# A change to a kernel

A Trainium2 kernel in raw Bass. Each change is traced through the code before it is run; then its result is given, and at the end why.

## The inputs

From the reference program:

~~~python
kernel_name = 'mk_conv_preact_d1_conv_nchw256_r4_664ca6'
_drawn_inputs = setup_inputs
def setup_inputs(seed: int=0):
    np.random.seed(seed)
    _w = jnp.asarray
    def _rec_inputs():
        import jax
        import jax.numpy as jnp
        _gk = jax.random.key(seed)
        x = -0.0003929 + 0.9999 * jax.random.normal(jax.random.fold_in(_gk, 1), (16, 64, 16, 16), jnp.float32)
        return x
    x = _rec_inputs()
    def _L0_conv_setup():
        import jax, jax.numpy as jnp
        import numpy as np
        HEADS = 8
        DIM_HEAD = 16
        DIM = 64
        HIDDEN = HEADS * DIM_HEAD
        EPS = 1e-05
        def group_norm(x, w, b, groups, eps=EPS):
            B, C, H, W = x.shape
            xg = x.reshape(B, groups, C // groups, H, W)
            mu = xg.mean(axis=(2, 3, 4), keepdims=True)
            var = xg.var(axis=(2, 3, 4), keepdims=True)
            xg = (xg - mu) * jax.lax.rsqrt(var + eps)
            x = xg.reshape(B, C, H, W)
            return x * w[None, :, None, None] + b[None, :, None, None]
        key = jax.random.key(seed)
        ks = jax.random.split(key, 4)
        B, H, W = (16, 16, 16)
        x = jax.random.normal(ks[0], (B, DIM, H, W), dtype=jnp.float32)
        qkv_w = jax.random.normal(ks[1], (3 * HIDDEN, DIM), dtype=jnp.float32) * 0.02
        qkv_b = jnp.zeros((3 * HIDDEN,), dtype=jnp.float32)
        out_w = jax.random.normal(ks[2], (DIM, HIDDEN), dtype=jnp.float32) * 0.02
        out_b = jnp.zeros((DIM,), dtype=jnp.float32)
        gn1_w = jnp.ones((DIM,), dtype=jnp.float32)
        gn1_b = jnp.zeros((DIM,), dtype=jnp.float32)
        gn2_w = jnp.ones((DIM,), dtype=jnp.float32)
        gn2_b = jnp.zeros((DIM,), dtype=jnp.float32)
        return {'x': x, 'gn1_w': gn1_w, 'gn1_b': gn1_b, 'qkv_w': qkv_w, 'qkv_b': qkv_b, 'out_w': out_w, 'out_b': out_b, 'gn2_w': gn2_w, 'gn2_b': gn2_b}
    _L0_conv_all = _L0_conv_setup()
    _L0_conv_in = {k: v for k, v in _L0_conv_all.items() if k in ('gn1_w', 'gn1_b', 'qkv_w', 'qkv_b', 'out_w', 'out_b', 'gn2_w', 'gn2_b')}
    del _L0_conv_all
    return {'x': x, 'L0_conv_gn1_w': _L0_conv_in['gn1_w'], 'L0_conv_gn1_b': _L0_conv_in['gn1_b'], 'L0_conv_qkv_w': _L0_conv_in['qkv_w'], 'L0_conv_qkv_b': _L0_conv_in['qkv_b'], 'L0_conv_out_w': _L0_conv_in['out_w'], 'L0_conv_out_b': _L0_conv_in['out_b'], 'L0_conv_gn2_w': _L0_conv_in['gn2_w'], 'L0_conv_gn2_b': _L0_conv_in['gn2_b']}
def setup_inputs(seed=0):
    import zlib
    import numpy as np
    out = dict(_drawn_inputs(seed))
    spreads = {'L0_conv_gn1_w': (1.0, 0.6),
     'L0_conv_gn1_b': (0.0, 0.507),
     'L0_conv_qkv_b': (0.0, 0.1),
     'L0_conv_out_b': (0.0, 0.1),
     'L0_conv_gn2_w': (1.0, 0.2),
     'L0_conv_gn2_b': (0.0, 0.1)}
    factors = {'L0_conv_qkv_w': 3.233}
    for name, (base, spread) in spreads.items():
        noise = np.random.default_rng([zlib.crc32(name.encode()), seed]).standard_normal(out[name].shape)
        drawn = base * np.exp(spread * noise) if base else spread * noise
        out[name] = jnp.asarray(drawn.astype(out[name].dtype))
    for name, factor in factors.items():
        out[name] = (out[name] * factor).astype(out[name].dtype)
    return out
~~~

## The kernel

This version passes the check below. Parts that the changes do not touch are left out, as marked.

~~~python
import numpy as np
import concourse.bass as bass
import concourse.mybir as mybir
from contextlib import ExitStack
F32 = mybir.dt.float32
F32R = mybir.dt.float32r
ALU = mybir.AluOpType
ACT = mybir.ActivationFunctionType
AX = mybir.AxisListType
IMAGES, CHANNELS, SIDE = 16, 64, 16
PIX = SIDE * SIDE
HEADS, DIM = 8, 16
HIDDEN = HEADS * DIM
PAIRS = IMAGES // 2
P = 2 * CHANNELS
CHUNKS = PIX // 128
BLOCKS = 2 * CHUNKS
GROUPS = 32
# ... lines 19 to 26 stand in the diff
def attention_kernel(nc, x, params, weights, b_qkv, matrices, out):
    ctx = ExitStack()
    with ctx:
        def sb(name, shape, dt=F32):
            return ctx.enter_context(nc.sbuf_tensor(name, shape, dt))
        def sem(name):
            return ctx.enter_context(nc.semaphore(name))
        x_sb = sb("x_sb", [P, PAIRS, PIX])
        par_avg = sb("par_avg", [P, PARAMS + P])
        par, avg_group = par_avg[:, 0:PARAMS], par_avg[:, PARAMS:PARAMS + P]
        mats = sb("mats", [P, MATRICES, P])
        w_all = sb("w_all", [P, 3 * HIDDEN + CHANNELS])
# ... lines 39 to 47 stand in the diff
        dev2 = sb("dev2", [P, PAIRS])
        gvar = sb("gvar", [P, PAIRS])
        pow_in = sb("pow_in", [P, PAIRS, 2])
# ... lines 51 to 58 left out
        xn = sb("xn", [P, 2, PIX])
        split = sb("split", [P, 2, 2, PIX], F32R)
        xt = sb("xt", [P, 2, 2, PIX], F32R)
        kmx = sb("kmx", [128, BLOCKS * HEADS])
        ek = sb("ek", [128, 2, BLOCKS * HIDDEN])
# ... lines 64 to 66 left out
        ks = sb("ks", [128, 2, BLOCKS * HEADS])
# ... lines 68 to 81 left out
        obc = sb("obc", [P, 1])
# ... lines 83 to 87 left out
        def bank(name, shape):
            return ctx.enter_context(nc.psum_tensor(name, shape, F32))
        kv_ps = [bank(f"kv_ps{u}", [128, BLOCKS, 2, HEADS, DIM]) for u in range(2)]
        q_ps = bank("q_ps", [128, 2, PIX])
        c_ps = bank("c_ps", [128, 512])
        o_ps = [bank(f"o_ps{u}", [128, 512]) for u in range(2)]
# ... lines 94 to 100 stand in the diff
        w_step = sem("w_step")
        w_ready = sem("w_ready")
        b_step = sem("b_step")
        b_ready = sem("b_ready")
        obc_done, obc_ready = sem("obc_done"), sem("obc_ready")
        xstat_ready, xmv_ready, gavg_done = sem("xstat_ready"), sem("xmv_ready"), sem("gavg_done")
# ... lines 107 to 115 stand in the diff
        qmax_ready, qexp_ready, rq_ready = sem("qmax_ready"), sem("qexp_ready"), sem("rq_ready")
        ctx_done, ctxm_ready, fold_done, fold_ready = (
            sem("ctx_done"), sem("ctxm_ready"), sem("fold_done"), sem("fold_ready"))
        out_done, ostat_ready, omv_ready = sem("out_done"), sem("ostat_ready"), sem("omv_ready")
        cen_done, cdev_ready, msq_ready = sem("cen_done"), sem("cdev_ready"), sem("msq_ready")
        var_done, ve_ready, gn2_step, gn2_ready = (
            sem("var_done"), sem("ve_ready"), sem("gn2_step"), sem("gn2_ready"))
        tm_ready = sem("tm_ready")
        tt_ready, res_ready = sem("tt_ready"), sem("res_ready")
        stored = [sem(f"stored{u}") for u in range(2)]
        def at(j, u, lag):
            return 2 * j + u + lag, (u + lag) % 2, j + (u + lag) // 2
        def rows(image):
# ... lines 129 to 134 stand in the diff
        def run_pipeline(eng, step, first, steady, last):
            a, b = steady if LOOPS else (last + 1, last + 1)
            for i in range(first, a):
                step(i // 2, i % 2)
            if b > a:
                with eng.Fori(a // 2, b // 2) as j:
                    for i in (a, a + 1):
# ... lines 142 to 147 stand in the diff
        @block.sync
# ... lines 149 to 167 stand in the diff
                sp.dma_start(o_pair[p], res[:, r, :]).then_inc(stored[r], DMA)
# ... lines 169 to 196 stand in the diff
                    minus_half[:, 2 * a:2 * b].rearrange("p (a t) -> p a t", t=2),
# ... lines 198 to 206 stand in the diff
                p, r, h = at(j, u, 0)
                if not there(p):
                    return
                wait(pool, kexp_ready, p + 1)
                wait(pool, tree_step, 3 * p)
                e = ek[:, r, :].rearrange("p (g d) -> p g d", d=DIM)
                nc.gpsimd.tensor_tensor(tree[:], e[:, :, 0:8], e[:, :, 8:16], ALU.add).then_inc(tree_step, 1)
                pool.wait_ge(tree_step, 3 * p + 1)
                nc.gpsimd.tensor_tensor(tree2[:], tree[:, :, 0:4], tree[:, :, 4:8],
                                        ALU.add).then_inc(tree_step, 1)
                pool.wait_ge(tree_step, 3 * p + 2)
                wait(pool, ksum_ready, p)
                nc.gpsimd.tensor_tensor(tree3[:], tree2[:, :, 0:2], tree2[:, :, 2:4],
                                        ALU.add).then_inc(tree_step, 1)
                pool.wait_ge(tree_step, 3 * p + 3)
                wait(pool, rks_ready, p - 1)
# ... lines 223 to 229 stand in the diff
                wait(pool, tm_ready, p + 1)
                wait(pool, tt_ready, p - 1)
# ... lines 232 to 234 left out
                nc.gpsimd.tensor_tensor(coef_q[:, r:r + 1], orstd[:, r:r + 1], par[:, GN2_W:GN2_W + 1],
                                        ALU.mult).then_inc(gn2_step, 1)
                pool.wait_ge(gn2_step, 2 * p + 2)
# ... lines 238 to 282 stand in the diff
                    return
                wait(act, ksub_ready, p + 1)
                nc.scalar.activation(ek[:, r, :], ek[:, r, :], ACT.Exp).then_inc(kexp_ready, 1)
            def query_exp(j, u):
                p, r, h = at(j, u, 0)
                if not there(p):
                    return
                wait(act, qmax_ready, p + 1)
                wait(act, out_done, p - 1)
                wait(act, rq_ready, p - 1)
                for image in range(2):
                    last = nc.scalar.activation(eq[:, r, image, :], q_ps[:, image, :], ACT.Exp,
                                                bias=nqmax[:, r, image:image + 1],
# ... lines 296 to 302 stand in the diff
                wait(act, rq_ready, p + 1)
                wait(act, out_done, p - 1)
                for image in range(2):
                    last = nc.scalar.activation(fold[:, r, image, :],
                                                fold_ps[:, image * CHANNELS:(image + 1) * CHANNELS],
# ... lines 308 to 314 stand in the diff
                wait(act, res_ready, p - 1)
# ... lines 316 to 349 stand in the diff
                        nc.tensor.matmul(kv_ps[r][:, image * CHUNKS + chunk, :, :, :], ones[:, 0:128],
                                         bsplit[:, HIDDEN:3 * HIDDEN], start=(chunk == 0), stop=False,
                                         skip_group_check=True)
                    for chunk in range(CHUNKS):
                        pixels = xt[:, r, image, chunk * 128:(chunk + 1) * 128]
                        for w in (w_hi, w_lo):
                            ins = nc.tensor.matmul(kv_ps[r][:, image * CHUNKS + chunk, :, :, :], pixels,
                                                   w[:, HIDDEN:3 * HIDDEN], start=False,
                                                   stop=(chunk == CHUNKS - 1 and w is w_lo),
# ... lines 359 to 368 stand in the diff
                                 skip_group_check=True)
                for w in (w_hi, w_lo):
                    ins = nc.tensor.matmul(q_ps[:, :, :], w[:, 0:HIDDEN], xt[:, r, :, :], start=False,
                                           stop=(w is w_lo), skip_group_check=True)
                ins.then_inc(q_done, 1)
            def context(j, u):
# ... lines 375 to 379 left out
                for blk in range(BLOCKS):
                    image, chunk = divmod(blk, CHUNKS)
                    cols = slice(blk * HIDDEN, (blk + 1) * HIDDEN)
                    ins = nc.tensor.matmul(ctx_ps[:, image * HIDDEN:(image + 1) * HIDDEN],
                                           vs[:, r, cols], ek[:, r, cols],
# ... lines 385 to 391 stand in the diff
                for image in range(2):
                    ins = nc.tensor.matmul(fold_ps[:, image * CHANNELS:(image + 1) * CHANNELS],
                                           ctxm[:, image, :], wo_sb[:], start=False, stop=True,
                                           skip_group_check=True)
                ins.then_inc(fold_done, 1)
            def outputs(j, u):
                p, r, h = at(j, u, -2)
                if not there(p):
                    return
                wait(pe, fold_ready, p + 1)
                wait(pe, tt_ready, p - 1)
                for image in range(2):
                    ins = nc.tensor.matmul(o_ps[r][image * CHANNELS:(image + 1) * CHANNELS, 0:PIX],
# ... lines 405 to 411 stand in the diff
                nc.tensor.matmul(o_ps[r][:, MEAN:MEAN + 1], mats[:, CENTER, :], omv[:, r, 0:1],
                                 start=True, stop=True).then_inc(cen_done, 1)
            def variance(j, u):
                p, r, h = at(j, u, -3)
                if not there(p):
                    return
                wait(pe, msq_ready, p + 1)
# ... lines 419 to 459 stand in the diff
                                        ALU.subtract).then_inc(gn_step, 1)
                dve.wait_ge(gn_step, s + 1)
                nc.vector.tensor_tensor(dev2[:, a:b], dev[:, a:b], dev[:, a:b], ALU.mult).then_inc(gn_step, 1)
                dve.wait_ge(gn_step, s + 2)
                nc.vector.tensor_tensor(gvar[:, a:b], dev2[:, a:b], avg[:, :, 1], ALU.add).then_inc(gn_step, 1)
                dve.wait_ge(gn_step, s + 3)
# ... lines 466 to 474 stand in the diff
                nc.vector.tensor_scalar(coef_a[:, a:b], rstd[:, a:b, 1], par[:, GN1_W:GN1_W + 1], None,
                                        ALU.mult).then_inc(gn_step, 1)
                nc.vector.tensor_scalar(coef_p[:, a:b], rstd[:, a:b, 0], 1.0, None, ALU.add)
                nc.vector.tensor_tensor(mean_r[:, a:b], rstd[:, a:b, 0], avg[:, :, 0],
                                        ALU.mult).then_inc(gn_step, 1)
                dve.wait_ge(gn_step, s + 5)
                nc.vector.tensor_tensor(mean_a[:, a:b], coef_a[:, a:b], avg[:, :, 0],
                                        ALU.mult).then_inc(gn_step, 1)
# ... lines 483 to 485 left out
                nc.vector.tensor_scalar(coef_b[:, a:b], mean_a[:, a:b], -1.0, par[:, GN1_B:GN1_B + 1],
                                        ALU.mult, ALU.add).then_inc(coef_ready, 1)
            def prepare_weights():
# ... lines 489 to 497 stand in the diff
                return kv_ps[r][:, :, 1, :, :]
            def per_head(t):
                return t.rearrange("p (b g d) -> p b g d", b=BLOCKS, g=HEADS)
# ... lines 501 to 503 left out
            def key_max(j, u):
                p, r, h = at(j, u, 0)
                if not there(p):
                    return
                wait(dve, kv_done, p + 1)
                wait(dve, ksub_ready, p)
                nc.vector.tensor_reduce(kmx[:], keys_of(r), AX.X, ALU.max).then_inc(kmax_ready, 1)
            def key_shift(j, u):
                p, r, h = at(j, u, 0)
                if not there(p):
                    return
                wait(dve, kmax_ready, p + 1)
                wait(dve, ctx_done, p - 1)
                nc.vector.tensor_tensor(per_head(ek[:, r, :]), keys_of(r), spread(kmx[:]),
                                        ALU.subtract).then_inc(ksub_ready, 1)
            def query_max(j, u):
                p, r, h = at(j, u, 0)
                if not there(p):
                    return
                wait(dve, q_done, p + 1)
                nc.vector.tensor_reduce(nqmax[:, r, :], q_ps[:, :, :], AX.X, ALU.max,
                                        negate=True).then_inc(qmax_ready, 1)
            def key_norm(j, u):
                p, r, h = at(j, u, -1)
                if not there(p):
                    return
                wait(dve, ksum_ready, p + 1)
                wait(dve, vs_ready, p)
                nc.vector.reciprocal(rks[:], ks[:, r, :]).then_inc(rks_ready, 1)
            def scale_values(j, u):
                p, r, h = at(j, u, -1)
                if not there(p):
                    return
                wait(dve, rks_ready, p + 1)
                wait(dve, ctx_done, p - 1)
# ... lines 539 to 545 stand in the diff
                wait(dve, fold_ready, p - 1)
                nc.vector.reciprocal(rq[:, r, :], qs[:, r, :]).then_inc(rq_ready, 1)
                wait(dve, ctx_done, p + 1)
                wait(dve, fold_done, p)
                nc.vector.tensor_tensor(ctxm[:], ctx_ps.rearrange("p (i d) -> p i d", i=2),
# ... lines 551 to 570 stand in the diff
            def deviation(j, u):
                p, r, h = at(j, u, -3)
                if not there(p):
                    return
                wait(dve, obc_ready, 1)
                wait(dve, cen_done, p + 1)
                nc.vector.tensor_tensor(cdev[:, r:r + 1], o_ps[r][:, MEAN:MEAN + 1], obc[:],
                                        ALU.add).then_inc(cdev_ready, 1)
            def squared_deviation(j, u):
                p, r, h = at(j, u, -3)
                if not there(p):
                    return
                wait(dve, cdev_ready, p + 1)
                nc.vector.scalar_tensor_tensor(out=msq[:, r:r + 1], in0=cdev[:, r:r + 1],
                                               scalar=cdev[:, r:r + 1], in1=omv[:, r, 1:2],
                                               op0=ALU.mult, op1=ALU.add).then_inc(msq_ready, 1)
# ... lines 587 to 599 stand in the diff
                wait(dve, stored[r], DMA * h)
                nc.vector.scalar_tensor_tensor(out=res[:, r, :], in0=x_sb[:, p, :], scalar=of(coef_p, p),
                                               in1=tt[:, r, :], op0=ALU.mult,
# ... lines 603 to 634 stand in the diff
    arr = {k: np.ascontiguousarray(v) for k, v in inputs.items()}
# ... lines 636 to 639 left out
    image = (c[:, None] // CHANNELS == c[None, :] // CHANNELS) / CHANNELS
    heads = c[:, None] // DIM == c[None, :] // DIM
    matrices = np.stack([np.eye(P) - image, image, heads], axis=1).astype(np.float32)
    data = {
# ... lines 644 to 650 stand in the diff
    args = [nc.dram_tensor(n + "_dram", a.shape, mybir.dt.from_np(a.dtype), kind="ExternalInput").ap()
# ... lines 652 to 656 left out
~~~

## The check

Each version is built for the chip and then run in the instruction-level simulator with its race detector on. The run must end, and the outputs must be finite and agree with the reference within bounds. A version can fail by a data race, a semaphore race, a deadlock, NaN or inf, wrong values, a read of memory that it has not written, or a refusal by the build. The simulator fills memory that was never written with NaN and refuses most reads of bytes that still belong to an earlier tile.

## Change 1, to the kernel above

~~~diff
--- before.py
+++ after.py
@@ -19,8 +19,8 @@
 GROUP_CH = CHANNELS // GROUPS
 EPS = 1e-5
 QSCALE = DIM ** -0.5
-FIRST = 2
-LOADS = ((0, 2), (2, 5), (5, 8))
+GROUPED = ((0, 1), (1, 3), (3, 5), (5, 8))
+DIRECT = 2
 DMA = 16
 GN1_W, GN1_B, OUT_B, GN2_W, GN2_B, PARAMS = range(6)
 CENTER, AVG_IMAGE, HEAD_MASK, MATRICES = range(4)
@@ -39,9 +39,9 @@
         w_f, wo_sb = w_all[:, 0:3 * HIDDEN], w_all[:, 3 * HIDDEN:]
         w_hi = sb("w_hi", [P, 3 * HIDDEN], F32R)
         w_lo = sb("w_lo", [P, 3 * HIDDEN], F32R)
-        brow = sb("brow", [64, 3 * HIDDEN])
-        bsplit = sb("bsplit", [64, 3 * HIDDEN], F32R)
-        ones = sb("ones", [64, 512], F32R)
+        brow = sb("brow", [P, 3 * HIDDEN])
+        bsplit = sb("bsplit", [P, 3 * HIDDEN], F32R)
+        ones = sb("ones", [P, 512], F32R)
         xstat = sb("xstat", [P, PAIRS, 6])
         xmv = sb("xmv", [P, PAIRS, 2])
         dev = sb("dev", [P, PAIRS])
@@ -94,7 +94,8 @@
         MEAN, VAR = PIX, PIX + 1
         ctx_ps = c_ps[:, 0:2 * HIDDEN]
         fold_ps = c_ps[:, 2 * HIDDEN:2 * HIDDEN + 2 * CHANNELS]
-        x_in = [sem(f"x_in{n}") for n in range(len(LOADS))]
+        gavg_banks = (o_ps[0], o_ps[1]) * 2
+        x_in = [sem(f"x_in{n}") for n in range(len(GROUPED))]
         par_in, mats_in, w_in, b_in = (sem(n) for n in ("par_in", "mats_in", "w_in", "b_in"))
         b_zero = sem("b_zero")
         ones_ready = sem("ones_ready")
@@ -107,9 +108,8 @@
         gn_step, pow_ready, rstd_ready = sem("gn_step"), sem("pow_ready"), sem("rstd_ready")
         coef_ready = sem("coef_ready")
         xn_ready, hi_ready, lo_ready = sem("xn_ready"), sem("hi_ready"), sem("lo_ready")
-        xt_high = sem("xt_high")
         xt_in = [sem(f"xt_in{u}") for u in range(2)]
-        kv_done, q_done = sem("kv_done"), sem("q_done")
+        image1_done, kv_done, q_done = sem("image1_done"), sem("kv_done"), sem("q_done")
         kmax_ready, ksub_ready, kexp_ready = sem("kmax_ready"), sem("ksub_ready"), sem("kexp_ready")
         tree_step = sem("tree_step")
         ksum_ready, rks_ready, vs_ready = sem("ksum_ready"), sem("rks_ready"), sem("vs_ready")
@@ -129,6 +129,8 @@
             return slice(image * CHANNELS, (image + 1) * CHANNELS)
         def there(p):
             return not isinstance(p, int) or 0 <= p < PAIRS
+        def stacked(p):
+            return not isinstance(p, int) or DIRECT <= p < PAIRS
         def wait(eng, semaphore, value):
             if not isinstance(value, int) or value > 0:
                 eng.wait_ge(semaphore, value)
@@ -142,6 +144,8 @@
                         step(j + (i // 2 - a // 2), i % 2)
             for i in range(b, last + 1):
                 step(i // 2, i % 2)
+        def group_of(p):
+            return next(g for g, (a, b) in enumerate(GROUPED) if p < b) if isinstance(p, int) else len(GROUPED) - 1
         def of(tensor, p):
             return tensor[:, bass.ds(p, 1)]
         block = ctx.enter_context(nc.Block())
@@ -149,19 +153,22 @@
         def _(sp):
             x_pair = x.rearrange("(p b) c n -> p (b c) n", b=2)
             o_pair = out.rearrange("(p b) c n -> p (b c) n", b=2)
-            for n, (a, b) in enumerate(LOADS):
+            for n, (a, b) in enumerate(GROUPED):
                 sp.dma_start(x_sb[:, a:b, :], x_pair[a:b].rearrange("p c n -> c p n")).then_inc(x_in[n], DMA)
             def stack(j, u):
                 p, r, h = at(j, u, 2)
-                if not there(p):
-                    return
-                wait(sp, lo_ready, p + 1)
+                if not stacked(p):
+                    return
+                wait(sp, hi_ready, p - 1)
                 wait(sp, q_done, p - 1)
-                for image in range(2):
-                    sp.dma_start(xt[rows(1 - image), r, image, :].bitcast(F32),
-                                 split[rows(image), r, 1, :].bitcast(F32)).then_inc(xt_in[r], DMA)
+                for part in range(2):
+                    if part:
+                        wait(sp, lo_ready, p - 1)
+                    for image in range(2):
+                        sp.dma_start(xt[rows(part), r, image, :].bitcast(F32),
+                                     split[rows(image), r, part, :].bitcast(F32)).then_inc(xt_in[r], DMA)
             def store(j, u):
-                p, r, h = at(j, u, -4)
+                p, r, h = at(j, u, -3)
                 if not there(p):
                     return
                 wait(sp, res_ready, p + 1)
@@ -169,28 +176,16 @@
             def step(j, u):
                 stack(j, u)
                 store(j, u)
-            run_pipeline(sp, step, -2, (4, 6), PAIRS + 3)
+            run_pipeline(sp, step, 0, (4, 6), PAIRS + 2)
             for u in range(2):
                 sp.wait_ge(stored[u], DMA * PAIRS // 2)
         @block.gpsimd
         def _(pool):
             nc.gpsimd.memset(brow[:], 0.0).then_inc(b_zero, 1)
-            pool.wait_ge(b_zero, 1)
-            for row in (0, 32):
-                pool.dma_start(brow[row:row + 1, :], b_qkv).then_inc(b_in, DMA)
             nc.gpsimd.memset(minus_half[:], -0.5)
             nc.gpsimd.memset(ones[:].bitcast(F32), 1.0).then_inc(ones_ready, 1)
-            def prepare_bias():
-                pool.wait_ge(b_in, 2 * DMA)
-                nc.gpsimd.tensor_scalar(brow[:, 0:HIDDEN], brow[:, 0:HIDDEN], QSCALE, None,
-                                        ALU.mult).then_inc(b_step, 1)
-                pool.wait_ge(b_step, 1)
-                nc.gpsimd.tensor_copy(bsplit[:], brow[:]).then_inc(b_step, 1)
-                pool.wait_ge(b_step, 2)
-                nc.gpsimd.tensor_tensor(bsplit[32:33, :], brow[32:33, :], bsplit[32:33, :].bitcast(F32),
-                                        ALU.subtract).then_inc(b_ready, 1)
-                pool.wait_ge(b_ready, 1)
-            def group_rstd(g, a, b):
+            def group_rstd(g):
+                a, b = GROUPED[g]
                 pool.wait_ge(pow_ready, g + 1)
                 nc.gpsimd.tensor_tensor(
                     rstd[:, a:b, :], pow_in[:, a:b, :],
@@ -198,9 +193,9 @@
                     ALU.pow).then_inc(rstd_ready, 1)
             def low_part(j, u):
                 p, r, h = at(j, u, 2)
-                if not there(p):
-                    return
-                wait(pool, hi_ready, p + 1)
+                if not stacked(p):
+                    return
+                wait(pool, hi_ready, p - 1)
                 nc.gpsimd.tensor_tensor(split[:, r, 1, :], xn[:, r, :], split[:, r, 0, :].bitcast(F32),
                                         ALU.subtract).then_inc(lo_ready, 1)
             def key_sums(j, u):
@@ -223,7 +218,7 @@
                 nc.gpsimd.tensor_tensor(ks[:, r, :], tree3[:, :, 0], tree3[:, :, 1],
                                         ALU.add).then_inc(ksum_ready, 1)
             def gn2_coefficients(j, u):
-                p, r, h = at(j, u, -4)
+                p, r, h = at(j, u, -3)
                 if not there(p):
                     return
                 wait(pool, ve_ready, p + 1)
@@ -238,45 +233,48 @@
                 nc.gpsimd.tensor_scalar(coef_r[:, r:r + 1], tm[:, r:r + 1], coef_q[:, r:r + 1],
                                         of(rest0, p), ALU.mult, ALU.add).then_inc(gn2_ready, 1)
             def step(j, u):
+                low_part(j, u)
                 gn2_coefficients(j, u)
-                low_part(j, u)
                 key_sums(j, u)
             pool.wait_ge(par_in, DMA)
             pool.wait_ge(ones_ready, 1)
-            prepare_bias()
-            group_rstd(0, 0, FIRST)
-            low_part(-1, 0)
-            low_part(-1, 1)
-            group_rstd(1, FIRST, PAIRS)
-            run_pipeline(pool, step, 0, (4, 6), PAIRS + 3)
+            group_rstd(0)
+            group_rstd(1)
+            pool.wait_ge(w_step, 2)
+            nc.gpsimd.tensor_tensor(w_lo[:], w_f, w_hi[:].bitcast(F32), ALU.subtract).then_inc(w_ready, 1)
+            group_rstd(2)
+            step(0, 0)
+            group_rstd(3)
+            run_pipeline(pool, step, 1, (4, 6), PAIRS + 2)
         @block.scalar
         def _(act):
             act.dma_start(par_avg[:], params).then_inc(par_in, DMA)
             act.dma_start(w_all[:], weights).then_inc(w_in, DMA)
+            act.wait_ge(b_zero, 1)
+            act.dma_start(brow[0:33:32, :], b_qkv).then_inc(b_in, DMA)
             act.dma_start(mats[:], matrices).then_inc(mats_in, DMA)
             act.preload_act_table(ACT.Exp)
             def split_weights():
                 act.wait_ge(w_step, 1)
                 nc.scalar.activation(w_hi[:], w_f[:], ACT.Copy).then_inc(w_step, 1)
             def affine(j, u):
-                p, r, h = at(j, u, 2)
-                if not there(p):
-                    return
-                wait(act, coef_ready, 1 if isinstance(p, int) and p < FIRST else 2)
-                wait(act, lo_ready, p - 1)
+                p, r, h = at(j, u, 3)
+                if not there(p):
+                    return
+                wait(act, coef_ready, group_of(p) + 1)
+                if stacked(p - 2):
+                    wait(act, lo_ready, p - 3)
+                else:
+                    wait(act, q_done, p - 1)
                 nc.scalar.activation(xn[:, r, :], x_sb[:, p, :], ACT.Identity, bias=of(coef_b, p),
                                      scale=of(coef_a, p)).then_inc(xn_ready, 1)
             def high_part(j, u):
-                p, r, h = at(j, u, 2)
-                if not there(p):
+                p, r, h = at(j, u, 3)
+                if not stacked(p):
                     return
                 wait(act, xn_ready, p + 1)
-                wait(act, xt_in[r], 2 * DMA * h)
+                wait(act, xt_in[r], 4 * DMA * (h - 1))
                 nc.scalar.activation(split[:, r, 0, :], xn[:, r, :], ACT.Copy).then_inc(hi_ready, 1)
-                wait(act, q_done, p - 1)
-                for image in range(2):
-                    last = nc.scalar.activation(xt[rows(image), r, image, :], xn[rows(image), r, :], ACT.Copy)
-                last.then_inc(xt_high, 1)
             def key_exp(j, u):
                 p, r, h = at(j, u, 0)
                 if not there(p):
@@ -296,7 +294,7 @@
                                                 accum_out=qs[:, r, image:image + 1])
                 last.then_inc(qexp_ready, 1)
             def fold_copy(j, u):
-                p, r, h = at(j, u, -2)
+                p, r, h = at(j, u, -1)
                 if not there(p):
                     return
                 wait(act, fold_done, p + 1)
@@ -308,7 +306,7 @@
                                                 ACT.Copy, scale=rq[:, r, image:image + 1])
                 last.then_inc(fold_ready, 1)
             def normalise(j, u):
-                p, r, h = at(j, u, -4)
+                p, r, h = at(j, u, -3)
                 if not there(p):
                     return
                 wait(act, gn2_ready, p + 1)
@@ -316,34 +314,35 @@
                 nc.scalar.activation(tt[:, r, :], o_ps[r][:, 0:PIX], ACT.Identity,
                                      bias=coef_r[:, r:r + 1], scale=coef_q[:, r:r + 1]).then_inc(tt_ready, 1)
             def step(j, u):
+                key_exp(j, u)
+                normalise(j, u)
                 affine(j, u)
+                query_exp(j, u)
+                fold_copy(j, u)
                 high_part(j, u)
-                normalise(j, u)
-                fold_copy(j, u)
-                key_exp(j, u)
-                query_exp(j, u)
+            affine(-2, 1)
+            split_weights()
             affine(-1, 0)
-            high_part(-1, 0)
-            split_weights()
             affine(-1, 1)
             high_part(-1, 1)
-            key_exp(0, 0)
-            query_exp(0, 0)
-            affine(0, 0)
-            high_part(0, 0)
-            run_pipeline(act, step, 1, (4, 6), PAIRS + 3)
+            step(0, 0)
+            run_pipeline(act, step, 1, (4, 6), PAIRS + 2)
         @block.tensor
         def _(pe):
-            def group_average(g, a, b):
+            def warm_up(count):
+                for n in range(count):
+                    nc.tensor.matmul(c_ps[:], ones[:, 0:128], ones[:], start=True, stop=True)
+            def group_average(g):
+                a, b = GROUPED[g]
                 pe.wait_ge(xmv_ready, g + 1)
-                nc.tensor.matmul(o_ps[g][:, 0:2 * (b - a)], avg_group,
+                wait(pe, coef_ready, g - 1)
+                nc.tensor.matmul(gavg_banks[g][:, 0:2 * (b - a)], avg_group,
                                  xmv[:, a:b, :], start=True, stop=True).then_inc(gavg_done, 1)
             def keys_values(j, u):
                 p, r, h = at(j, u, 1)
-                if not there(p):
-                    return
-                wait(pe, xt_in[r], 2 * DMA * (h + 1))
-                wait(pe, xt_high, p + 1)
+                if not stacked(p):
+                    return
+                wait(pe, xt_in[r], 4 * DMA * (h)   )
                 wait(pe, vs_ready, p - 1)
                 for image in range(2):
                     for chunk in range(CHUNKS):
@@ -359,10 +358,10 @@
                                                    skip_group_check=True)
                 ins.then_inc(kv_done, 1)
             def queries(j, u):
-                p, r, h = at(j, u, 0)
-                if not there(p):
-                    return
-                wait(pe, xt_in[r], 2 * DMA * (h + 1))
+                p, r, h = at(j, u, 1)
+                if not stacked(p):
+                    return
+                wait(pe, xt_in[r], 4 * DMA * (h)   )
                 wait(pe, qexp_ready, p)
                 nc.tensor.matmul(q_ps[:, :, :], bsplit[:, 0:HIDDEN],
                                  ones[:].rearrange("p (i n) -> p i n", i=2), start=True, stop=False,
@@ -385,7 +384,7 @@
                                            start=(blk == 0), stop=(chunk == CHUNKS - 1), skip_group_check=True)
                 ins.then_inc(ctx_done, 1)
             def folds(j, u):
-                p, r, h = at(j, u, -2)
+                p, r, h = at(j, u, -1)
                 if not there(p):
                     return
                 wait(pe, ctxm_ready, p + 1)
@@ -405,7 +404,7 @@
                                            fold[:, r, image, :], eq[:, r, image, :], start=True, stop=True)
                 ins.then_inc(out_done, 1)
             def centre(j, u):
-                p, r, h = at(j, u, -3)
+                p, r, h = at(j, u, -2)
                 if not there(p):
                     return
                 wait(pe, omv_ready, p + 1)
@@ -419,41 +418,88 @@
                 nc.tensor.matmul(o_ps[r][:, VAR:VAR + 1], mats[:, AVG_IMAGE, :], msq[:, r:r + 1],
                                  start=True, stop=True).then_inc(var_done, 1)
             def step(j, u):
-                queries(j, u)
-                folds(j, u)
-                centre(j, u)
-                keys_values(j, u)
                 outputs(j, u)
                 variance(j, u)
                 context(j, u)
+                keys_values(j, u)
+                folds(j, u)
+                centre(j, u)
+                queries(j, u)
+            def direct_keys_values(p):
+                pe.wait_ge(xn_ready, p + 1)
+                pe.wait_ge(w_step, 1)
+                for image in (1, 0):
+                    for chunk in range(CHUNKS):
+                        ins = nc.tensor.matmul(kv_ps[p][:, image * CHUNKS + chunk, :, :, :],
+                                               xn[rows(image), p, chunk * 128:(chunk + 1) * 128],
+                                               w_f[rows(image), HIDDEN:3 * HIDDEN], start=(chunk == 0),
+                                               stop=False, skip_group_check=True)
+                    if image == 1:
+                        ins.then_inc(image1_done, 1)
+            def direct_bias(p):
+                pe.wait_ge(b_ready, 1)
+                for blk in range(BLOCKS):
+                    if blk == CHUNKS:
+                        pe.wait_ge(image1_done, 2 * p + 1)
+                    ins = nc.tensor.matmul(kv_ps[p][:, blk, :, :, :], ones[:, 0:128],
+                                           bsplit[:, HIDDEN:3 * HIDDEN], start=False,
+                                           stop=(blk % CHUNKS == CHUNKS - 1), skip_group_check=True)
+                ins.then_inc(kv_done, 1)
+            def direct_queries_1(p):
+                wait(pe, qexp_ready, p)
+                nc.tensor.matmul(q_ps[:, 1, :], w_f[rows(1), 0:HIDDEN], xn[rows(1), p, :],
+                                 start=True, stop=False, skip_group_check=True).then_inc(image1_done, 1)
+            def direct_queries_0(p):
+                pe.wait_ge(image1_done, 2 * p + 2)
+                nc.tensor.matmul(q_ps[:, 0, :], w_f[rows(0), 0:HIDDEN], xn[rows(0), p, :],
+                                 start=False, stop=False, skip_group_check=True)
+                nc.tensor.matmul(q_ps[:, :, :], bsplit[:, 0:HIDDEN],
+                                 ones[:].rearrange("p (i n) -> p i n", i=2), start=False, stop=True,
+                                 skip_group_check=True).then_inc(q_done, 1)
+            pe.wait_ge(ones_ready, 1)
+            warm_up(WARM[0])
             pe.wait_ge(par_in, DMA)
-            group_average(0, 0, FIRST)
-            group_average(1, FIRST, PAIRS)
+            group_average(0)
+            warm_up(WARM[1])
+            group_average(1)
+            warm_up(WARM[5])
+            direct_keys_values(0)
+            direct_queries_1(0)
+            direct_bias(0)
+            direct_queries_0(0)
+            group_average(2)
+            warm_up(WARM[2])
+            direct_keys_values(1)
+            direct_bias(1)
+            warm_up(WARM[3])
+            direct_queries_1(1)
+            direct_queries_0(1)
+            group_average(3)
             pe.wait_ge(mats_in, DMA)
-            nc.tensor.matmul(c_ps[:, 0:1], mats[:, CENTER, :], par[:, OUT_B:OUT_B + 1],
+            pe.wait_ge(coef_ready, 3)
+            nc.tensor.matmul(o_ps[0][:, 0:1], mats[:, CENTER, :], par[:, OUT_B:OUT_B + 1],
                              start=True, stop=True).then_inc(obc_done, 1)
-            pe.wait_ge(ones_ready, 1)
-            pe.wait_ge(b_ready, 1)
+            warm_up(WARM[4])
             pe.wait_ge(w_ready, 1)
-            keys_values(-1, 1)
-            queries(0, 0)
+            step(0, 1)
+            pe.wait_ge(coef_ready, len(GROUPED))
             pe.wait_ge(obc_ready, 1)
-            keys_values(0, 0)
-            run_pipeline(pe, step, 1, (3, 7), PAIRS + 2)
+            run_pipeline(pe, step, 2, (3, 7), PAIRS + 2)
         @block.vector
         def _(dve):
-            def channel_stats(g, a, b):
-                for n, (first, last) in enumerate(LOADS):
-                    for p in range(max(a, first), min(b, last)):
-                        dve.wait_ge(x_in[n], DMA)
-                        nc.vector.bn_stats(xstat[:, p, :], x_sb[:, p, :]).then_inc(xstat_ready, 1)
+            def raw_stats(g, first, last):
+                dve.wait_ge(x_in[g], DMA)
+                for p in range(first, last):
+                    nc.vector.bn_stats(xstat[:, p, :], x_sb[:, p, :]).then_inc(xstat_ready, 1)
+            def channel_moments(g):
+                a, b = GROUPED[g]
                 for p in range(a, b):
                     dve.wait_ge(xstat_ready, p + 1)
                     ins = nc.vector.bn_aggr(xmv[:, p, :], xstat[:, p, :])
                 ins.then_inc(xmv_ready, 1)
-            def group_variance(g, a, b):
-                n = b - a
-                avg = o_ps[g][:, 0:2 * n].rearrange("p (a t) -> p a t", t=2)
+            def group_variance(g):
+                a, b = GROUPED[g]
+                avg = gavg_banks[g][:, 0:2 * (b - a)].rearrange("p (a t) -> p a t", t=2)
                 s = GN_STEPS * g
                 dve.wait_ge(gavg_done, g + 1)
                 nc.vector.tensor_tensor(dev[:, a:b], xmv[:, a:b, 0], avg[:, :, 0],
@@ -466,9 +512,9 @@
                 nc.vector.tensor_scalar(pow_in[:, a:b, 0], gvar[:, a:b], EPS, None, ALU.add)
                 nc.vector.tensor_scalar(pow_in[:, a:b, 1], gvar[:, a:b], 1.0 + EPS, EPS * EPS,
                                         ALU.mult, ALU.add).then_inc(pow_ready, 1)
-            def group_coefficients(g, a, b):
-                n = b - a
-                avg = o_ps[g][:, 0:2 * n].rearrange("p (a t) -> p a t", t=2)
+            def group_coefficients(g):
+                a, b = GROUPED[g]
+                avg = gavg_banks[g][:, 0:2 * (b - a)].rearrange("p (a t) -> p a t", t=2)
                 s = GN_STEPS * g
                 dve.wait_ge(rstd_ready, g + 1)
                 dve.wait_ge(par_in, DMA)
@@ -489,9 +535,17 @@
                 dve.wait_ge(w_in, DMA)
                 nc.vector.tensor_scalar(w_f[:, 0:HIDDEN], w_f[:, 0:HIDDEN], QSCALE, None,
                                         ALU.mult).then_inc(w_step, 1)
-            def low_weights():
-                dve.wait_ge(w_step, 2)
-                nc.vector.tensor_tensor(w_lo[:], w_f[:], w_hi[:].bitcast(F32), ALU.subtract).then_inc(w_ready, 1)
+            def scale_bias():
+                dve.wait_ge(b_in, DMA)
+                nc.vector.tensor_scalar(brow[:, 0:HIDDEN], brow[:, 0:HIDDEN], QSCALE, None,
+                                        ALU.mult).then_inc(b_step, 1)
+            def bias_high():
+                dve.wait_ge(b_step, 1)
+                nc.vector.tensor_copy(bsplit[:], brow[:]).then_inc(b_step, 1)
+            def bias_low():
+                dve.wait_ge(b_step, 2)
+                nc.vector.tensor_tensor(bsplit[32:33, :], brow[32:33, :], bsplit[32:33, :].bitcast(F32),
+                                        ALU.subtract).then_inc(b_ready, 1)
             def keys_of(r):
                 return kv_ps[r][:, :, 0, :, :]
             def values_of(r):
@@ -539,7 +593,7 @@
                 nc.vector.tensor_tensor(per_head(vs[:, r, :]), values_of(r), spread(rks[:]),
                                         ALU.mult).then_inc(vs_ready, 1)
             def mask_context(j, u):
-                p, r, h = at(j, u, -2)
+                p, r, h = at(j, u, -1)
                 if not there(p):
                     return
                 wait(dve, qexp_ready, p + 1)
@@ -551,20 +605,20 @@
                                         mats[:, HEAD_MASK, :].unsqueeze(1).broadcast_to([P, 2, HIDDEN]),
                                         ALU.mult).then_inc(ctxm_ready, 1)
             def output_stats(j, u):
-                p, r, h = at(j, u, -3)
+                p, r, h = at(j, u, -2)
                 if not there(p):
                     return
                 wait(dve, out_done, p + 1)
                 wait(dve, omv_ready, p)
                 nc.vector.bn_stats(ostat[:], o_ps[r][:, 0:PIX]).then_inc(ostat_ready, 1)
             def output_moments_waits(j, u):
-                p, r, h = at(j, u, -3)
+                p, r, h = at(j, u, -2)
                 if not there(p):
                     return
                 wait(dve, ostat_ready, p + 1)
                 wait(dve, tm_ready, p - 1)
             def output_moments(j, u):
-                p, r, h = at(j, u, -3)
+                p, r, h = at(j, u, -2)
                 if not there(p):
                     return
                 nc.vector.bn_aggr(omv[:, r, :], ostat[:]).then_inc(omv_ready, 1)
@@ -587,13 +641,13 @@
                 nc.vector.tensor_tensor(tm[:, r:r + 1], cdev[:, r:r + 1], omv[:, r, 0:1],
                                         ALU.subtract).then_inc(tm_ready, 1)
             def variance_eps(j, u):
-                p, r, h = at(j, u, -4)
+                p, r, h = at(j, u, -3)
                 if not there(p):
                     return
                 wait(dve, var_done, p + 1)
                 nc.vector.tensor_scalar(ve[:, r:r + 1], o_ps[r][:, VAR:VAR + 1], EPS, None, ALU.add).then_inc(ve_ready, 1)
             def finish(j, u):
-                p, r, h = at(j, u, -4)
+                p, r, h = at(j, u, -3)
                 if not there(p):
                     return
                 wait(dve, tt_ready, p + 1)
@@ -603,32 +657,53 @@
                                                op1=ALU.add).then_inc(res_ready, 1)
             def step(j, u):
                 key_max(j, u)
+                deviation(j, u)
+                key_norm(j, u)
+                squared_deviation(j, u)
+                scale_values(j, u)
+                variance_eps(j, u)
+                key_shift(j, u)
+                query_max(j, u)
+                mask_context(j, u)
                 output_stats(j, u)
-                variance_eps(j, u)
                 output_moments_waits(j, u)
-                key_norm(j, u)
+                finish(j, u)
                 output_moments(j, u)
-                mask_context(j, u)
-                key_shift(j, u)
-                scale_values(j, u)
-                deviation(j, u)
-                query_max(j, u)
-                squared_deviation(j, u)
-                finish(j, u)
-            channel_stats(0, 0, FIRST)
-            group_variance(0, 0, FIRST)
+            raw_stats(0, 0, 1)
+            channel_moments(0)
+            group_variance(0)
             prepare_weights()
-            group_coefficients(0, 0, FIRST)
-            low_weights()
-            channel_stats(1, FIRST, PAIRS)
-            group_variance(1, FIRST, PAIRS)
+            raw_stats(1, 1, 3)
+            channel_moments(1)
+            group_coefficients(0)
+            group_variance(1)
+            scale_bias()
+            bias_high()
+            bias_low()
+            group_coefficients(1)
+            raw_stats(2, 3, 5)
+            channel_moments(2)
+            key_max(0, 0)
+            group_variance(2)
+            key_shift(0, 0)
+            query_max(0, 0)
+            group_coefficients(2)
+            raw_stats(3, 5, 8)
+            channel_moments(3)
+            key_max(0, 1)
+            key_norm(0, 1)
+            group_variance(3)
+            scale_values(0, 1)
+            key_shift(0, 1)
+            query_max(0, 1)
             dve.wait_ge(obc_done, 1)
-            nc.vector.tensor_copy(obc[:], c_ps[:, 0:1]).then_inc(obc_ready, 1)
-            step(0, 0)
-            group_coefficients(1, FIRST, PAIRS)
-            run_pipeline(dve, step, 1, (4, 8), PAIRS + 3)
+            nc.vector.tensor_copy(obc[:], o_ps[0][:, 0:1]).then_inc(obc_ready, 1)
+            mask_context(0, 1)
+            group_coefficients(3)
+            run_pipeline(dve, step, 2, (4, 8), PAIRS + 2)
 GN_STEPS = 6
 LOOPS = True
+WARM = (5, 6, 2, 2, 4, 2)
 def kernel(**inputs):
     import concourse.bacc as bacc
     from concourse.bass_utils import run_bass_kernel_spmd
@@ -644,7 +719,7 @@
         "x": arr["x"].reshape(IMAGES, CHANNELS, PIX),
         "params": np.concatenate([params, group.astype(np.float32)], axis=1),
         "weights": np.concatenate([np.concatenate([arr["L0_conv_qkv_w"].T] * 2), arr["L0_conv_out_w"].T], axis=1),
-        "b_qkv": arr["L0_conv_qkv_b"].reshape(1, 3 * HIDDEN),
+        "b_qkv": np.stack([arr["L0_conv_qkv_b"]] * 2),
         "matrices": matrices,
     }
     nc = bacc.Bacc("TRN2", target_bir_lowering=False, num_devices=1)
~~~

### Trace

1. Hunks in order.
- Constants: `LOADS`/`FIRST` become `GROUPED` (four load and statistics groups) and `DIRECT = 2`.
- `brow`, `bsplit`, `ones` grow from 64 to 128 partitions.
- `gavg_banks` puts the group averages in `o_ps[0]`, `o_ps[1]` in turn; `x_in` has four semaphores.
- `xt_high` goes, `image1_done` comes.
- `stacked(p)` and `group_of(p)` are added.
- sync: `stack` issues four DMAs per pair into `xt`, for pairs 2 and up; `store` has lag -3.
- gpsimd: the bias work leaves, `w_lo` arrives, four `group_rstd` calls, `low_part` only for stacked pairs.
- scalar: bias DMA, `affine` and `high_part` at lag 3, new order in `step`, new prologue.
- tensor: warm-ups into `c_ps`, direct fp32 products for pairs 0 and 1, new lags, `obc` product in `o_ps[0]`.
- vector: bias work, new prologue, new lags.
- End: `WARM`, and `b_qkv` with two rows.

2. Space and bias. Growing the partition count of `brow`, `bsplit` and `ones` leaves bytes per partition the same. `brow[:]` is zeroed by gpsimd with `b_zero`; scalar waits `b_zero` 1 and loads `brow[0:33:32, :]`, two rows (0 and 32) matching the stacked `b_qkv`. That is a single DMA, so `dve.wait_ge(b_in, DMA)` is its full count. `scale_bias`, `bias_high`, `bias_low` are chained by `b_step` 1, 2 and `b_ready`. Row 0 of `bsplit` holds the high part, row 32 the rest, the others zero. Every row of `ones` is written before `ones_ready`. This closes.

3. Do the direct products accumulate correctly? `kv_ps[p]` is 4 x 256 x 4 = 4096 bytes: blocks 0 and 1 in one bank, 2 and 3 in the next. Image 1 (rows 64 to 127) writes blocks 2 and 3, image 0 writes blocks 0 and 1, so the two row tiles use different banks. `start=(chunk == 0)` clears a bank's bits and chunk 1 overwrites its own columns, which agrees with the Trainium skill, "PSUM — Partial Sum Buffer", on zero regions. The bias then adds with `start=False`. Before block 2 there is `pe.wait_ge(image1_done, 2 * p + 1)`. Increments are 1 (kv of pair 0), 2 (queries of pair 0), 3, 4, so each wait names its own increment.

`q_ps` is one bank. Image 1 has `start=True`; image 0 follows only after `pe.wait_ge(image1_done, 2 * p + 2)`, finds clear bits and overwrites; the bias adds to both halves. This closes.

4. Average banks. `group_average(2)` reuses `o_ps[0]` after `wait(pe, coef_ready, 1)`, and group 3 reuses `o_ps[1]` after `coef_ready` 2. The `obc` product into `o_ps[0]` waits `coef_ready` 3. Readers of `avg` precede the `coef_ready` increment of their group. Closed.

5. The `xt` path. For p = 2, `stack(0, 0)` waits `hi_ready` 1 and `q_done` 1, then `lo_ready` 1 for the second part. Four DMAs give 64 on `xt_in[0]`; `keys_values` for p = 2 has h = 1 and waits 64. For p = 4 h = 2 and the wait is 128. `high_part` for p = 4 waits 64, so the old `split` slot has been read. For p = 4, `stack` waits `q_done` 3, pair 2's queries. Closed.

6. Scalar queue by hand.
- `affine(-2, 1)`: p = 0, waits `coef_ready` 1.
- `split_weights`: waits `w_step` 1, raises it to 2.
- `affine(-1, 0)`: p = 1, `coef_ready` 2, `q_done` 0, which is no wait.
- `affine(-1, 1)`: p = 2, `coef_ready` 2 and `q_done` 1.
- `high_part(-1, 1)`: p = 2.
- `step(0, 0)`: `key_exp` p = 0, `normalise` absent, `affine` p = 3, `query_exp` p = 0, `fold_copy` absent, `high_part` p = 3.

`q_done` 1 is reachable: pair 0's direct queries have `wait(pe, qexp_ready, 0)`, no wait, and need `xn_ready`, `w_step`, `b_ready` and tensor's own `image1_done`.

7. Can `affine` for p = 3 be passed? There r = 1 and `stacked(p - 2)` is `stacked(1)`, which is false because `DIRECT` is 2. The branch taken is `wait(act, q_done, p - 1)`, so `q_done >= 2`. It protects `xn[:, 1, :]`, which pair 1's products read.

Who raises `q_done` to 2? Only `direct_queries_0(1)`, since the stacked `queries` start at p = 2, after it on the tensor queue. Before it comes `direct_queries_1(1)`, whose first line is `wait(pe, qexp_ready, p)`, that is `qexp_ready >= 1`.

Who raises `qexp_ready` to 1? `query_exp` for pair 0, through `last.then_inc(qexp_ready, 1)`. Its only call for pair 0 is in scalar's `step(0, 0)`; the old prologue call `query_exp(0, 0)` was removed. In the new `step` the order is `key_exp`, `normalise`, `affine`, `query_exp`. So it stands behind the `affine` that waits.

8. Is there a way round? The Trainium skill, "TensorE: Matmul & The Clock Gate", says ScalarE is strict FIFO; `query_exp` cannot overtake the blocked `affine`. On the tensor engine the matmuls also keep program order, and the wait stands ahead of both query products of pair 1. No other increment of either semaphore is printed, and the three left-out gaps lie outside these functions' waits. The cycle is: scalar `affine(3)` -> `q_done` 2 -> tensor `direct_queries_1(1)` -> `qexp_ready` 1 -> scalar `query_exp(0)`, behind `affine(3)`.

9. Does something earlier fail? Up to that point vector reaches `key_max(0, 0)`, `group_variance(2)`, `key_shift(0, 0)`, `query_max(0, 0)`, `group_coefficients(2)`; tensor passes `group_average(2)`, pair 1's keys, values and bias, and the warm-ups. gpsimd forms `w_lo` after `w_step` 2, then `group_rstd(2)`. `w_f` is read by tensor only after `w_step` 1. The fp32 operands `xn` and `w_f` match each other, and both start at partition 0 or 64. Warm-ups write `c_ps`, which nobody reads yet. No earlier fault is seen.

10. Weighing: the cycle of step 7 needs no particular timing; it closes on every schedule, with `q_done` at 1 and `qexp_ready` at 0. The remaining changed pieces that were traced close. The forecast is a deadlock early in the run, at scalar's `step(0, 0)`.

Verdict before the run: it deadlocks (chance of passing: 3 in 100).

### Result

The version deadlocked.

~~~text
DeadlockException: Deadlock detected!
simulate(): machine quiescent with 35 timeline(s) still parked — deadlock:
  core 0 I-149: parked on SemWait { wait: SyncWait { sync_type: semaphore, id: 120, ant_name: Some("pow_ready"), wait_mode: sem_ge_imm, wait_value: Some(4), wait_reg: None }, receive_overhead_ns: 35 }
  core 0 I-328: parked on SemWait { wait: SyncWait { sync_type: semaphore, id: 130, ant_name: Some("q_done"), wait_mode: sem_ge_imm, wait_value: Some(2), wait_reg: None }, receive_overhead_ns: 8 }
  core 0 I-529: parked on SemWait { wait: SyncWait { sync_type: semaphore, id: 139, ant_name: Some("qexp_ready"), wait_mode: sem_ge_imm, wait_value: Some(1), wait_reg: None }, receive_overhead_ns: 29 }
[cut]
~~~

## Trying a fix

Step 7 found this cycle: `q_done` 2 is scalar's `affine` of pair 3, `qexp_ready` 1 is tensor's `direct_queries_1(1)`, and `pow_ready` 4 is gpsimd's `group_rstd(3)`, stranded downstream. The repair must run `query_exp(0, 0)` before that `affine`; only the prologue needs it. The patch also writes out the scalar loop (4, 6), which is one trip of two steps.

~~~diff
--- before.py
+++ after.py
@@ -326,6 +326,9 @@
             affine(-1, 1)
             high_part(-1, 1)
-            step(0, 0)
-            run_pipeline(act, step, 1, (4, 6), PAIRS + 2)
+            key_exp(0, 0)
+            query_exp(0, 0)
+            affine(0, 0)
+            high_part(0, 0)
+            run_pipeline(act, step, 1, (4, 4), PAIRS + 2)
         @block.tensor
         def _(pe):
~~~

Pair 0's `query_exp` needs only `q_done` 1 through `query_max(0, 0)`, so `qexp_ready` 1 frees pair 1's queries and then `affine` of pair 3. Later `affine` calls wait for `lo_ready`, raised a step earlier. With (4, 4) no scalar step stands in a loop; `there(8)` and `stacked(8)` cut off the missing pair, and absolute counts stay. The remaining risk is a race or a wait in a part that the deadlock had hidden. Chance of passing: 85 in 100.

The patched version passed the check.

The run confirms the reordered prologue: the deadlock is gone, with no race or wrong value, though no chip run was made. The patch cures the cycle and adds no wait; it gives up the new `step` order in one trip. Changing (4, 6) to (4, 4) writes out scalar's loop of one trip as plain steps. No run tested that hunk alone.

## Why change 1 failed

The rule that decides the case comes from the code: a wait must not precede, on its own in-order queue, the instruction that leads to its increment. Before the change the prologue called `query_exp(0, 0)` ahead of `affine(0, 0)`, and that `affine` waited for `lo_ready`, which owes nothing to pair 0's query exponentials. A chip would hang too, since ScalarE's queue is strict FIFO by the Trainium skill's PSUM page.

The trace in hindsight. Step 7 decided it, with step 8 closing the cycle.

Step 8 is false in "the three left-out gaps": ten gaps are marked left out.

Step 9 stops vector's reach short, at `group_coefficients(2)`: `key_max(0, 1)` needs `kv_done` 2, which `direct_bias(1)` raises ahead of the blocked wait, so vector goes on to `gavg_done` 4 in `group_variance(3)`. Behind `direct_queries_0(1)` on the tensor queue stands `group_average(3)`, which is why gpsimd parks in `group_rstd(3)`.

Step 6 ends at `step(0, 0)` and does not follow scalar's steady trips. There (4, 6) at lag 3 reaches pair 8, past `PAIRS`, and `there(8)` and `stacked(8)` cut it off.

To carry over. When a prologue call is replaced by a reordered per-step function, follow each wait on that in-order queue to its increment and check that no producer in the chain stands later on the same queue, above all in first trips that take a special branch.
